# A change to a kernel

A Trainium2 kernel in raw Bass. Each change is traced through the code before it is run; then its result is given, and at the end why.

## The inputs

From the reference program:

~~~python
kernel_name = 'mk_vit_tower_cls_d1_tok_img1024_r4_911b40'
~~~

The reference program's inputs, by name, type and shape:

~~~text
x: float32 [32, 3, 256, 256]
cls_tok: float32 [1, 1, 256]
L0_tok_scharr: float32 [2, 1, 3, 3]
L0_attn_W1: float32 [256, 1024]
L0_attn_b1: float32 [1024]
L0_attn_W2: float32 [256, 256]
L0_attn_b2: float32 [256]
L0_attn_gamma: float32 [256]
L0_attn_beta: float32 [256]
L0_ffn_r1_w: float32 [128, 262]
L0_ffn_r1_b: float32 [128]
L0_ffn_r2_w: float32 [32, 128]
L0_ffn_w_up: float32 [32, 1024, 256]
L0_ffn_w_down: float32 [32, 256, 512]
L0_ffn_a_up: float32 [16, 256, 256]
L0_ffn_a_down: float32 [16, 256, 128]
~~~

## The kernel

This version passes the check below. Parts that the changes do not touch are left out, as marked.

~~~python
from contextlib import ExitStack
import numpy as np
import concourse.bass as bass
from concourse import mybir
P = 128
C3 = 3
D = 256
R = 256
S = R + 1
H = 16
DH = D // H
NE = 32
HID = 128
NST = 8
INTER = 512
AINTER = 128
# ... lines 17 to 20 left out
GRAY = (0.2989, 0.587, 0.114)
# ... lines 22 to 31 left out
CMV = CMK + 256
CBE = CMV + 512
CLE = CBE + 128
CIE = CLE + 128
# ... lines 36 to 43 left out
CBH = CP1 + 2
CRS = CBH + 128
CQM = CRS + 1
CE2 = CQM + 8
NC_ = CE2 + 2
def constants(nb):
# ... lines 50 to 67 left out
    c[:, CBE:CBE + 128] = e[:, None] == e[None, :]
    c[:, CLE:CLE + 128] = (e[:, None] == e[None, :]) & (ch[:, None] < ch[None, :])
# ... lines 70 to 84 left out
    c[:, CBH:CBH + 128] = -0.5 * c[:, CBE:CBE + 128]
# ... lines 86 to 88 left out
def build(nc, x, cls_rows, w1, b1uv, b1qk, w2, b2, gb, taps, r1w, r1s, r1b, r2w, wexp, consts, out,
          NB=32, CAP=321):
    f32, f32r, bf16, i32 = mybir.dt.float32, mybir.dt.float32r, mybir.dt.bfloat16, mybir.dt.int32
# ... lines 92 to 94 left out
    JN = NB // 4
    CH = JN * S
    ctx = ExitStack()
    with ctx:
# ... lines 99 to 101 left out
        def sem(name):
            assert name not in names
            names.add(name)
# ... lines 105 to 110 left out
        cst = sb("cst", [P, NC_])
        ident = cst[:, CI:CI + 128]
# ... lines 113 to 116 left out
        slot_token = sb("slot_token", [P, 3 * NE], i32)
# ... lines 118 to 146 left out
        ps_all = ctx.enter_context(nc.psum_tensor("ps_s", [P, 2, 2, 2, D], f32))
        ps_s = [ps_all[:, i] for i in range(2)]
# ... lines 149 to 180 left out
        with nc.Block() as block:
            loads = [
                (cst[:, :], consts), (w1f, w1.rearrange("(k p) n -> p k n", p=P)), (w2f, w2.rearrange("(k p) n -> p k n", p=P)),
# ... lines 184 to 211 left out
            def _(dve):
                tally = [0]
                def link(ins):
                    tally[0] += 1
                    ins.then_inc(su_dve, 1)
                    dve.wait_ge(su_dve, tally[0])
# ... lines 218 to 221 left out
                link(nc.vector.tensor_scalar(ve["z"][:, 0:1], mv["z"][:, 0, 1:2], LN_EPS, None, ALU.add))
# ... lines 223 to 225 left out
                for kt in range(2):
                    nc.vector.tensor_scalar(betaf[:, kt, :], ident, 0.0, gbf[:, 2 + kt:3 + kt], ALU.mult, ALU.add)
# ... lines 228 to 233 left out
                for dy in range(3):
                    for f in range(2):
                        shift = cst[0:3 * HB, CSH + 32 * dy:CSH + 32 * dy + 32]
# ... lines 237 to 239 left out
                        else:
                            last = nc.vector.scalar_tensor_tensor(band[:, f, :], shift, tap, band[:, f, :], ALU.mult, ALU.add)
# ... lines 242 to 246 left out
                nc.vector.tensor_tensor(uvp[:, 0, :], ps_f[1][:, :], b1uv_sb[:, :], ALU.add)
                link(nc.vector.tensor_tensor(bias2[:, :], ps_av[0][:, 0:256], b2f, ALU.add))
                dve.wait_ge(su_act, 1)
                for a in range(2):
                    nc.vector.tensor_scalar(kc[:, a, :], cst[:, CMK + 128 * a:CMK + 128 * a + 128], qkcf[:, 2 + a, 0:1], None, ALU.mult)
                    nc.vector.tensor_scalar(qc[:, a, :], cst[:, CQM:CQM + 8], qkcf[:, a, 0:1], None, ALU.mult)
                    nc.vector.tensor_scalar(bk4[:, 2 * a:2 * a + 2], b1qk_sb[:, 2:4], cst[:, CE2 + a:CE2 + a + 1], None, ALU.mult)
                dve.wait_ge(su_pool, 2)
                link(nc.vector.tensor_tensor(
                    vcf[0:96, :].rearrange("p (e c x) -> p e c x", e=2, c=8)[:, :, :, 0:DH],
                    cst[0:96, CMV:CMV + 512].rearrange("p (e c x) -> p e c x", e=2, c=8)[:, :, :, 0:DH],
# ... lines 258 to 262 left out
                nc.vector.tensor_scalar(r1st[:, :], r1st[:, :], cst[0:96, CRS:CRS + 1], None, ALU.mult)
                dve.wait_ge(su_act, 2)
                link(nc.vector.tensor_tensor(ccv[0:32, :].rearrange("p (h d) -> p h d", d=DH),
                                             uvc[0:32, 256:512].rearrange("p (h d) -> p h d", d=DH),
                                             sccf[0:32, :].unsqueeze(2).to_broadcast([32, H, DH]), ALU.mult))
            @block.tensor
            def _(pe):
# ... lines 270 to 274 left out
                for m in range(4):
                    for kt in range(2):
                        last = nc.tensor.matmul(ps_s[0][:, 0, 0, 32 * m:32 * m + 32], w1f[:, kt, 512 + 128 * m:640 + 128 * m],
# ... lines 278 to 289 left out
            def _(act):
                act.wait_ge(su_pe, 2)
                act.wait_ge(loaded, 16 * len(loads))
                for m in range(4):
                    nc.scalar.activation(qkcf[:, m, :], ps_s[0][:, 0, 0, 32 * m:32 * m + 32], ACT.Silu, bias=b1qk_sb[:, m:m + 1])
# ... lines 295 to 369 left out
        def _(pe):
# ... lines 371 to 387 left out
            def proj_qk(n, m, kind, unit):
# ... lines 389 to 391 left out
                for a in range(2):
                    col = 512 + 256 * kind + 128 * a
                    for kt in range(2):
                        last = mm3(bank(unit)[:, 256 * a:256 * a + 256],
                                   (w1s[:, 0, kt, col:col + 128], w1s[:, 1, kt, col:col + 128]),
# ... lines 397 to 416 left out
            def score(n, r, m, t):
# ... lines 418 to 421 left out
                for kt in range(2):
                    for j in range(4):
                        last = nc.tensor.matmul(ps_s[j // 2][:, j % 2, kt, :], k2[r % 2][32 * j:32 * j + 32, e, a, kt * 128:kt * 128 + 128],
# ... lines 425 to 519 left out
        def _(act):
            def body(n, r):
                a, b, c, d, e, gm = n + 2, n + 1, n, n - 1, n - 2, n + 3
                def silu_scores(t):
                    act.wait_ge(scores, 4 * c + t + 1)
                    wait(act, av_ps, 4 * (c - 1) + t + 1)
                    for i in range(2):
                        nc.scalar.activation(at[:, t, 2 * i:2 * i + 2, :, 0:R].rearrange("p j k q -> p (j k) q"),
                                             ps_s[i][:, :, :, :].rearrange("p j k q -> p (j k) q"), ACT.Silu).then_inc(attn, 1)
# ... lines 529 to 532 left out
                def silu_q():
                    act.wait_ge(qk_ps, 2 * b + 1)
                    for t in range(2):
                        last = nc.scalar.activation(q2[(r + 1) % 2][:, t, :], bank("B1")[:, 256 * t:256 * t + 256], ACT.Silu,
                                                    bias=b1qk_sb[:, t:t + 1])
                    last.then_inc(qk_act, 1)
                def silu_k():
                    act.wait_ge(qk_ps, 2 * b + 2)
                    for t in range(2):
                        for par in range(2):
                            last = nc.scalar.activation(k2[(r + 1) % 2][:, par, t, :], bank("B2")[:, 256 * t:256 * t + 256], ACT.Silu,
                                                        bias=bk4[:, 2 * par + t:2 * par + t + 1], scale=cst[:, CE2 + par:CE2 + par + 1])
# ... lines 545 to 574 left out
                if has(gm):
                    act.wait_ge(x_loaded, 32 * (gm + 1))
                    wait(act, gray_out, 16 * gm)
                    nc.scalar.activation(g[:, :, :], xb[:, :, 0, :], ACT.Copy,
                                         scale=float(np.float32(GRAY[0]) / 2)).then_inc(gray_a, 1)
# ... lines 580 to 614 left out
        def _(dve):
            def norm_stats(src, k, done_bn, done_stat, done_ve, eps, m):
# ... lines 617 to 623 left out
                if done_ve is not None:
                    nc.vector.tensor_scalar(ve[k][:, :], mv[k][:, :, 1], eps, None, ALU.add).then_inc(done_ve, 1)
# ... lines 626 to 633 left out
            def body(n, r):
                a, b, c, d, e, gm = n + 2, n + 1, n, n - 1, n - 2, n + 3
                def edges(hf):
# ... lines 637 to 639 left out
                    nc.vector.tensor_tensor(h0[:, hf, :], edge[:, hf, 0, :], edge[:, hf, 1, :], ALU.add).then_inc(h0_done, 1)
# ... lines 641 to 647 left out
                def biased(hf):
                    dve.wait_ge(uv_ps, 2 * b + hf + 1)
                    wait(dve, uv_act, 2 * b + hf - 1)
                    nc.vector.tensor_tensor(uvp[:, hf, :], bank(("B3", "B4")[hf])[:, :], b1uv_sb[:, :], ALU.add).then_inc(uv_sum, 1)
# ... lines 652 to 668 left out
                if has(gm):
                    dve.wait_ge(gray_a, gm + 1)
                    nc.vector.scalar_tensor_tensor(g[:, :, :], xb[:, :, 1, :], float(np.float32(GRAY[1]) / 2), g[:, :, :],
                                                   ALU.mult, ALU.add).then_inc(gray_sum, 1)
# ... lines 673 to 676 left out
                if has(gm):
                    dve.wait_ge(gray_sum, 2 * gm + 1)
                    nc.vector.scalar_tensor_tensor(g[:, :, :], xb[:, :, 2, :], float(np.float32(GRAY[2]) / 2), g[:, :, :],
                                                   ALU.mult, ALU.add).then_inc(gray_sum, 1)
                if has(d):
# ... lines 682 to 685 left out
                    nc.vector.tensor_tensor(h2[:, :, :], bank("D3")[:, :].rearrange("p (a q) -> p a q", a=2), h0b[(r - 1) % 4][:, :, :],
                                            ALU.add).then_inc(h2_done, 1)
# ... lines 688 to 704 left out
                if has(d):
# ... lines 706 to 710 left out
                    nc.vector.tensor_scalar(sq[:, :, 0:1], mv["x"][:, :, 1:2], float(D) / (D - 1), None, ALU.mult).then_inc(mean_sq, 1)
                    nc.vector.tensor_reduce(stats8[:, :, 2:3], xf[:, :, :], AX.X, ALU.min)
                    dve.wait_ge(mean_sq, d + 1)
                    nc.vector.tensor_tensor(sq[:, :, 1:2], sq[:, :, 1:2], mv["x"][:, :, 1:2], ALU.add).then_inc(var_sq, 1)
                if has(b):
                    biased(1)
                if has(d):
# ... lines 718 to 720 left out
                    for hf in range(2):
                        nc.vector.tensor_scalar(axf[:, hf, :], axf[:, hf, :], 1e-6, None, ALU.is_lt, ALU.add,
                                                accum_out=stats8[:, hf, 5:6])
                    dve.wait_ge(sq_root, d + 1)
                    nc.vector.tensor_copy(stats8[:, :, 1:2], sq[:, :, 0:1])
                    nc.vector.tensor_scalar(stats8[:, :, 4:5], sq[:, :, 1:2], float(D) ** 0.5, None, ALU.mult).then_inc(st_done, 1)
# ... lines 727 to 732 left out
        def _(pool):
# ... lines 734 to 736 left out
            def body(n, r):
# ... lines 738 to 747 left out
                if has(a):
                    pool.wait_ge(h0_done, 2 * a + 2)
                    wait(pool, h2_done, a - 3)
                    nc.gpsimd.tensor_tensor(h0b[(r + 2) % 4][:, :, :], h0[:, :, :],
                                            bias2[:, :].unsqueeze(1).to_broadcast([P, 2, D]), ALU.add).then_inc(h0b_done, 1)
# ... lines 753 to 797 left out
            def link(ins, value=None):
                tally[0] += 1
                assert value is None or value == tally[0], (value, tally[0])
                ins.then_inc(s, 1)
                eng.wait_ge(s, tally[0])
# ... lines 803 to 810 left out
        def tiles(k, n):
            return ps_s[k][:, :, :, :].rearrange("p a k q -> p (a k q)")[:, 0:n * NE].rearrange("p (t e) -> p t e", e=NE)
# ... lines 813 to 831 left out
        def _(dve):
# ... lines 833 to 837 left out
            nc.vector.tensor_tensor(clsr, h0[:, 1, :], bias2[:, :], ALU.add)
            dve.wait_ge(ct_pe, 1)
            link(nc.vector.tensor_tensor(y[B, 0, :].rearrange("p (c e d) -> p e c d", e=2, d=DH),
                                         ps_av[0][B, :].rearrange("p (e c x) -> p e c x", e=2, c=8)[:, :, :, 0:DH],
                                         ccv[B, :].rearrange("p (c e d) -> p e c d", e=2, d=DH), ALU.add))
# ... lines 843 to 845 left out
            link(nc.vector.tensor_scalar(ve["z"][B, 0:1], mv["z"][B, 0, 1:2], LN_EPS * S * S, None, ALU.add), 5)
# ... lines 847 to 853 left out
            link(nc.vector.tensor_tensor(h2[B, 0, :], ps_f[1][B, 0:256], clsr[B, :], ALU.add))
# ... lines 855 to 863 left out
            nc.vector.tensor_scalar(sq[B, 0, 0:1], mv["x"][B, 0, 1:2], float(D) / (D - 1), None, ALU.mult)
            link(nc.vector.tensor_tensor(sq[B, 0, 1:2], mv["x"][B, 0, 0:1], mv["x"][B, 0, 0:1], ALU.mult))
            link(nc.vector.tensor_tensor(sq[B, 0, 1:2], sq[B, 0, 1:2], mv["x"][B, 0, 1:2], ALU.add), SQ_)
            dve.wait_ge(ct_act, 1)
            link(nc.vector.tensor_scalar(axf[B, 0, :], axf[B, 0, :], 1e-6, None, ALU.is_lt, ALU.add, accum_out=stats8[B, 0, 5:6]))
            dve.wait_ge(ct_pool, 3)
            link(nc.vector.tensor_copy(stats8[B, 0, 1:2], sq[B, 0, 0:1]))
            link(nc.vector.tensor_scalar(stats8[B, 0, 4:5], sq[B, 0, 1:2], float(D) ** 0.5, None, ALU.mult), ST_)
            dve.wait_ge(ct_pe, 4)
            link(nc.vector.tensor_copy(xft[:, 0, :, 0:128], zps))
            dve.wait_ge(ct_pe, 5)
            nc.vector.tensor_tensor(xft[:, 1, :, 0:128], zps, xft[:, 0, :, 0:128].bitcast(f32), ALU.subtract)
            link(nc.vector.tensor_copy(stt[0:NST, 0:128], ps_av[0][0:NST, 0:128]), XT_)
            dve.wait_ge(ct_pe, 6)
            link(nc.vector.tensor_copy(pre_cls[:, :], ps_f[1][:, 256:384]), PRE_)
        @block.gpsimd
        def _(pool):
            pool.wait_ge(ct_dve, 5)
            nc.gpsimd.tensor_tensor(rs["z"][B, 0:1], ve["z"][B, 0:1], n05[B, 0:1], ALU.pow).then_inc(ct_pool, 1)
            pool.wait_ge(ct_dve, VH_)
            nc.gpsimd.tensor_scalar(ve["h"][B, 0:1], mv["h"][B, 0, 1:2], LN_EPS, None, ALU.add).then_inc(cls_var, 1)
            pool.wait_ge(cls_var, 1)
            nc.gpsimd.tensor_tensor(rs["h"][B, 0:1], ve["h"][B, 0:1], n05[B, 0:1], ALU.pow).then_inc(ct_pool, 1)
            pool.wait_ge(ct_dve, SQ_)
            nc.gpsimd.tensor_tensor(sq[B, 0, :], sq[B, 0, :], n05[B, 2:4], ALU.pow).then_inc(ct_pool, 1)
        @block.scalar
        def _(act):
            def gelu(c):
                act.wait_ge(hid_load[c], 16)
                nc.scalar.activation(hid[c][:, 0:TI * P], hid[c][:, 0:TI * P], ACT.Gelu, bias=r1b_c[:, 0:1]).then_inc(hid_act, 1)
            gelu(0)
            gelu(1)
            act.wait_ge(ct_dve, XF_)
            nc.scalar.activation(axf[B, 0, :], xf[B, 0, :], ACT.Abs).then_inc(ct_act, 1)
            gelu(2)
            gelu(3)
            act.wait_ge(ct_dve, PRE_)
            nc.scalar.activation(pre_cls[:, :], pre_cls[:, :], ACT.Gelu, bias=r1b_c[:, 0:1]).then_inc(hid_act, 1)
        @block.tensor
        def _(pe):
            def logits(c):
                pe.wait_ge(hid_act, c + 1)
                for i in range(TI):
                    q = 4 * i + c
                    nc.tensor.matmul(tiles(q // 32, 32)[:, q % 32, :], hid[c][:, i * P:(i + 1) * P], r2w_sb[:, :], start=True, stop=True)
            for t in range(4):
                last = nc.tensor.transpose(ps_av[0][B, 128 * t:128 * t + 128], clsav[:, t, :], ident)
            last.then_inc(ct_pe, 1)
            pe.wait_ge(ct_dve, Z_)
            for kt in range(2):
                last = nc.tensor.transpose(ps_f[0][:, 128 * kt:128 * kt + 128], z[:, 0, kt * 128:kt * 128 + 128], ident)
            last.then_inc(ct_pe, 1)
            logits(0)
            pe.wait_ge(ct_dve, ZT_)
            for kt in range(2):
                last = mm3(ps_f[1][:, 0:256], (zt[:, 0, kt, 0:128], zt[:, 1, kt, 0:128]), (w2s[:, 0, kt, :], w2s[:, 1, kt, :]), kt == 0, kt == 1)
            last.then_inc(ct_pe, 1)
            logits(1)
            pe.wait_ge(ct_dve, XF_)
            for kt in range(2):
                last = nc.tensor.transpose(ps_f[0][:, 128 * kt:128 * kt + 128], xf[:, 0, kt * 128:kt * 128 + 128], ident)
            last.then_inc(ct_pe, 1)
            pe.wait_ge(ct_dve, ST_)
            nc.tensor.transpose(ps_av[0][0:NST, 0:128], stats8[:, 0, :], ident).then_inc(ct_pe, 1)
            logits(2)
            pe.wait_ge(ct_dve, XT_)
            for kt in range(2):
                mm3(ps_f[1][:, 256:384], (r1ws[:, 0, kt, :], r1ws[:, 1, kt, :]), (xft[:, 0, kt, 0:128], xft[:, 1, kt, 0:128]), kt == 0, False)
            nc.tensor.matmul(ps_f[1][:, 256:384], r1st[:, :], stt[:, 0:128], start=False, stop=True).then_inc(ct_pe, 1)
            logits(3)
            pe.wait_ge(hid_act, 5)
            nc.tensor.matmul(ps_av[1][:, 0:NE], pre_cls[:, :], r2w_sb[:, :], start=True, stop=True)
        classes.close()
        ph1.close()
        WAU = 2 * 2 * INTER
        WDN = WAU + 2 * 2 * AINTER
        WCOL = WDN + 5 * D
        WMID = WDN // 2
        raw_stack = ExitStack()
        raw = [raw_stack.enter_context(nc.sbuf_tensor(f"raw{i}", [P, WCOL], f32)) for i in range(2)]
        up_load = [sem("up_load0"), sem("up_load1")]
        down_load = [sem("down_load0"), sem("down_load1")]
        router = ExitStack()
# ... lines 947 to 952 stand in the diff
        TINY = 2.0 ** -126
        ROUND = 1.5 * 2.0 ** 23
        H3 = 3 * NE
        pool_ = s2("shared", [P, 27712])
        def region(at_, shape, dt=f32):
            n = int(np.prod(shape[1:])) // (2 if dt == bf16 else 1)
            t = pool_[:, at_:at_ + n]
            t = t.bitcast(dt) if dt != f32 else t
            if len(shape) == 3:
                t = t.rearrange("p (a b) -> p a b", a=shape[1])
            return t
        Q32, Q16 = NQ * NE, NQ * NE // 2
        dlog, expd, rest, score_t = (region(Q32 * k, [P, NQ, NE]) for k in range(4))
        first, second, routed, sign_fs, hit, hit2 = (region(4 * Q32 + Q16 * k, [P, NQ, NE], bf16) for k in range(6))
        ex0 = 4 * Q32 + 6 * Q16
        score_e, cand_x, rank, weighed = (region(ex0 + CH * k, [P, CH]) for k in range(4))
        score_a = region(ex0 + 4 * CH, [P, SCA])
        junk_v, junk_a = weighed[:, 0:CH], rank[:, 0:SCA]
        picked = expd
        LO, HI, HP = NQ * P // 2, NQ * H3 // 2, NQ * 2 * H3 // 2
        at_lo = [region(LO * k, [P, NQ, P], bf16) for k in range(2)]
        at_hi = [region(2 * LO + HI * k, [P, NQ, H3], bf16) for k in range(2)]
        hi_pt = [region(2 * LO + 2 * HI + HP * k, [P, NQ, 2 * H3], bf16) for k in range(2)]
        assert ex0 + 4 * CH + SCA <= 27712 and 2 * LO + 2 * HI + 2 * HP <= 27712
        iota_b = s2("iota_b", [P, NE], bf16)
        iota_h = s2("iota_h", [P, H3], bf16)
        iota_l = s2("iota_l", [P, P], bf16)
        code2 = s2("code2", [P, NQ, 2], bf16)
        e_two = s2("e_two", [P, NQ, 2], bf16)
        hi_two = s2("hi_two", [P, 2, NQ, 2], bf16)
        lo_two = s2("lo_two", [P, 2, NQ, 2], bf16)
        top = s2("top", [P, NQ])
        gap = s2("gap", [P, NQ])
        gap_e = s2("gap_e", [P, NQ])
        den = s2("den", [P, NQ])
        pair = s2("pair", [P, NQ])
        who = s2("who", [P, 2, NQ])
        mine = s2("mine", [P, 2, NQ])
        ia = s2("ia", [P, 2, NQ], i32)
        ib = s2("ib", [P, 2, NQ], i32)
        slot1 = s2("slot1", [P, 2, NQ])
        slot_i = s2("slot_i", [P, 2, NQ], i32)
        vacant = s2("vacant", [P, H3])
# ... lines 996 to 1009 stand in the diff
        offset = s2("offset", [P, 1])
        groups = [(k, min(32, NT - 32 * k)) for k in range((NT + 31) // 32)]
        banks = [ps_av[0], ps_av[1], ps_f[0], ps_f[1]]
        iota_m = cst[:, CIE:CIE + NE].unsqueeze(1).to_broadcast([P, NQ, NE])
        se = score_e.rearrange("p (j s) -> p j s", s=S)
        def wide(t, n=NQ):
            return t.unsqueeze(2).to_broadcast([P, n, NE])
        def twos(t, w):
            return t.unsqueeze(2).to_broadcast([P, NQ, w // 2, 2])
        def row2(t, w):
            return t[:, :].rearrange("p (h z) -> p h z", z=2).unsqueeze(1).to_broadcast([P, NQ, w // 2, 2])
        def by2(t):
            return t.rearrange("p q (h z) -> p q h z", z=2)
        block_stack = ExitStack()
        block = block_stack.enter_context(nc.Block())
        rt_dve, d_ready, gap_ready, exp_done, gap_done, meta_ready, score_ready, clsk_ready = (sem(n) for n in (
            "rt_dve", "d_ready", "gap_ready", "exp_done", "gap_done", "meta_ready", "score_ready", "clsk_ready"))
        se_ps, secls_ps, se_act, se_ready, cand_set, counted, signs, totals, cut_set = (sem(n) for n in (
            "se_ps", "secls_ps", "se_act", "se_ready", "cand_set", "counted", "signs", "totals", "cut_set"))
        sign_done, x_act, x_dve, sum_ps, off_step, off_set, v_ready, kept_ready, vt_ps, vcls_ps = (sem(n) for n in (
            "sign_done", "x_act", "x_dve", "sum_ps", "off_step", "off_set", "v_ready", "kept_ready", "vt_ps", "vcls_ps"))
        hot_hi, hip_done, hot_done, inv_ps, meta_out = (sem(n) for n in ("hot_hi", "hip_done", "hot_done", "inv_ps", "meta_out"))
        @block.sync
        def _(sp):
            for m in range(2):
                sp.dma_start(raw[m][:, 0:WDN], wexp[m, :, 0:WDN]).then_inc(up_load[m], 16)
            sp.dma_start(raw[0][:, WDN:WCOL], wexp[0, :, WDN:WCOL]).then_inc(down_load[0], 16)
            sp.wait_ge(meta_ready, 1)
            for c in range(4):
                for hf in range(2):
                    sp.dma_start(by_image[c * JN:(c + 1) * JN, 1 + 128 * hf:129 + 128 * hf, D:ROW].rearrange("b p w -> p b w"),
                                 meta[:, 4 * hf + c:NT:8, :]).then_inc(meta_out, 16)
            sp.dma_start(by_image[:, 0, D:ROW], meta[B, NT, :]).then_inc(meta_out, 16)
            sp.wait_ge(meta_out, 144)
        @block.scalar
        def _(act):
            act.wait_ge(d_ready, 1)
            nc.scalar.activation(expd, dlog, ACT.Exp).then_inc(exp_done, 1)
            act.wait_ge(gap_ready, 1)
            nc.scalar.activation(gap_e[:, :], gap[:, :], ACT.Exp).then_inc(gap_done, 1)
            act.wait_ge(se_ps, 1)
            for b in range(2, 4):
# ... lines 1052 to 1072 stand in the diff
                    o, i = (t[:, 0:NT, 0:H3].rearrange("p (j f c) h -> p f j c h", f=2, c=4)[:, hf] for t in (hi_pt[k], at_hi[k]))
                    nc.scalar.activation(o, i, ACT.Copy, scale=cst[:, CP1 + hf:CP1 + hf + 1])
                nc.scalar.activation(hi_pt[k][:, NT, 0:H3], at_hi[k][:, NT, :], ACT.Copy, scale=0.0).then_inc(hip_done, 1)
        @block.tensor
        def _(pe):
            pe.wait_ge(score_ready, 1)
            for i in range(TI):
                last = nc.tensor.transpose(banks[i // 4][:, 128 * (i % 4):128 * (i % 4) + 128],
                                           score_t[:, 4 * i:4 * i + 4, :].rearrange("p c e -> p (c e)"), ident)
# ... lines 1082 to 1101 stand in the diff
                for i in range(half * TI // 2, (half + 1) * TI // 2):
                    at_ = S * (i // 2) + 1 + 128 * (i % 2)
                    last = nc.tensor.transpose(tiles(half, 32)[:, (4 * i) % 32:(4 * i) % 32 + 4, :].rearrange("p c e -> p (c e)"),
                                               weighed[:, at_:at_ + 128], ident)
                last.then_inc(vt_ps, 1)
            pe.wait_ge(kept_ready, 1)
            nc.tensor.matmul(ps_av[0][0:NB, 0:NE], clsk[:, 0:NB], cst[:, CBE:CBE + NE], start=True, stop=True).then_inc(vcls_ps, 1)
            cuts = (0, 33, NQ)
            for k in range(2):
                pe.wait_ge(hip_done, k + 1)
                for half in range(2):
                    pe.wait_ge(hot_done, 2 * k + half + 1)
                    for q in range(cuts[half], cuts[half + 1]):
                        last = nc.tensor.matmul(ps_f[0][:, 0:2 * H3], at_lo[k][:, q, :], hi_pt[k][:, q, :],
                                                start=k == 0 and q == 0, stop=k == 1 and q == NQ - 1)
            last.then_inc(inv_ps, 1)
        @block.vector
        def _(dve):
            tally = {}
            def link(ins, s=rt_dve):
                tally[s] = tally.get(s, 0) + 1
# ... lines 1123 to 1130 stand in the diff
            nc.vector.memset(mine[:, :, NT:NQ], 0.0)
            nc.vector.tensor_copy(iota_b[:, :], cst[:, CIE:CIE + NE])
            nc.vector.tensor_scalar(iota_h[:, :], cst[:, CIO:CIO + H3], -192.0, None, ALU.add)
            nc.vector.tensor_copy(iota_l[:, :], cst[:, CIO:CIO + P])
            link(nc.vector.tensor_copy(code2[:, :, :], cst[:, CTN:CTN + NQ].unsqueeze(2).to_broadcast([P, NQ, 2])))
            for k, n in groups:
                nc.vector.tensor_reduce(top[:, 32 * k:32 * k + n], tiles(k, n), AX.X, ALU.max)
            link(nc.vector.tensor_reduce(top[:, NT:NQ], ps_av[1][:, 0:NE], AX.X, ALU.max))
            for k, n in groups:
                nc.vector.tensor_tensor(dlog[:, 32 * k:32 * k + n, :], tiles(k, n), wide(top[:, 32 * k:32 * k + n], n), ALU.subtract)
            link(nc.vector.tensor_tensor(dlog[:, NT, :], ps_av[1][:, 0:NE], top[:, NT:NQ].to_broadcast([P, NE]), ALU.subtract), d_ready)
            link(nc.vector.scalar_tensor_tensor(hit, dlog, 0.0, iota_m, ALU.is_equal, ALU.mult))
            link(nc.vector.tensor_reduce(who[:, 0, :], hit, AX.X, ALU.min))
            link(nc.vector.tensor_copy(e_two[:, :, :], who[:, 0, :].unsqueeze(2).to_broadcast([P, NQ, 2])))
            link(nc.vector.tensor_tensor(by2(first), row2(iota_b, NE), twos(e_two[:, :, :], NE), ALU.is_equal))
            link(nc.vector.scalar_tensor_tensor(rest, first, -1e30, dlog, ALU.mult, ALU.add))
            link(nc.vector.tensor_reduce(gap[:, :], rest, AX.X, ALU.max), gap_ready)
            link(nc.vector.tensor_tensor(hit, rest, wide(gap[:, :]), ALU.is_equal))
            link(nc.vector.tensor_tensor(hit2, hit, iota_b[:, :].unsqueeze(1).to_broadcast([P, NQ, NE]), ALU.mult))
            link(nc.vector.tensor_reduce(who[:, 1, :], hit2, AX.X, ALU.min))
            link(nc.vector.tensor_copy(e_two[:, :, :], who[:, 1, :].unsqueeze(2).to_broadcast([P, NQ, 2])))
            link(nc.vector.tensor_tensor(by2(second), row2(iota_b, NE), twos(e_two[:, :, :], NE), ALU.is_equal))
            nc.vector.tensor_tensor(routed, first, second, ALU.add)
            dve.wait_ge(exp_done, 1)
            link(nc.vector.tensor_reduce(den[:, :], expd, AX.X, ALU.add))
            link(nc.vector.reciprocal(den[:, :], den[:, :]))
            link(nc.vector.tensor_tensor(expd, expd, wide(den[:, :]), ALU.mult))
            link(nc.vector.tensor_tensor(score_t, expd, routed, ALU.mult), score_ready)
            link(nc.vector.tensor_tensor(clsk[0:32, :].rearrange("p (c e) -> p c e", c=4),
                                         score_t[0:32, NT, :].unsqueeze(1).to_broadcast([32, 4, NE]),
                                         cst[0:32, CTK:CTK + 4].unsqueeze(2).to_broadcast([32, 4, NE]), ALU.mult), clsk_ready)
            dve.wait_ge(gap_done, 1)
            link(nc.vector.tensor_scalar(pair[:, :], gap_e[:, :], 1.0, None, ALU.add))
            link(nc.vector.reciprocal(pair[:, :], pair[:, :]))
            nc.vector.tensor_copy(meta[:, :, 0], pair[:, :])
            nc.vector.tensor_tensor(meta[:, :, 1], gap_e[:, :], pair[:, :], ALU.mult)
            link(nc.vector.tensor_scalar(meta[:, :, 2], who[:, 0, :], 64.0, None, ALU.add), meta_ready)
            nc.vector.tensor_tensor(sign_fs, first, second, ALU.subtract)
            dve.wait_ge(se_ps, 1)
            for b in range(2):
                last = nc.vector.tensor_copy(se[:, 2 * b:2 * b + 2, 1:S], banks[b][:, :].rearrange("p (j s) -> p j s", j=2))
            dve.wait_ge(secls_ps, 1)
# ... lines 1173 to 1197 stand in the diff
            for half in range(2):
                h0_, h1_ = half * CH // 2, (half + 1) * CH // 2
                link(nc.vector.scalar_tensor_tensor(weighed[:, h0_:h1_], rank[:, h0_:h1_], offset[:, 0:1], cand_x[:, h0_:h1_],
                                                    ALU.add, ALU.mult), v_ready)
            link(nc.vector.tensor_tensor(clsk[:, 0:NB].rearrange("p (c j) -> p c j", c=4),
                                         weighed.rearrange("p (j s) -> p j s", s=S)[:, :, 0].unsqueeze(1).to_broadcast([P, 4, JN]),
                                         cst[:, CTM:CTM + NB].rearrange("p (c j) -> p c j", c=4), ALU.mult), kept_ready)
            for g_, n in groups:
                dve.wait_ge(vt_ps, g_ + 1)
                q = slice(32 * g_, 32 * g_ + n)
                link(nc.vector.tensor_tensor(picked[:, q, :], tiles(g_, n), sign_fs[:, q, :], ALU.mult))
                nc.vector.tensor_reduce(mine[:, 0, q], picked[:, q, :], AX.X, ALU.max)
                nc.vector.tensor_reduce(mine[:, 1, q], picked[:, q, :], AX.X, ALU.min)
            dve.wait_ge(vcls_ps, 1)
            link(nc.vector.tensor_tensor(picked[0:NB, NT, :], ps_av[0][0:NB, 0:NE], sign_fs[0:NB, NT, :], ALU.mult))
            nc.vector.tensor_reduce(mine[0:NB, 0, NT:NQ], picked[0:NB, NT, :], AX.X, ALU.max)
            link(nc.vector.tensor_reduce(mine[0:NB, 1, NT:NQ], picked[0:NB, NT, :], AX.X, ALU.min))
            nc.vector.tensor_scalar(ia[:, 0, :], mine[:, 0, :], 1.0 / LEV, None, ALU.mult)
            nc.vector.tensor_scalar(ia[:, 1, :], mine[:, 1, :], -1.0 / LEV, None, ALU.mult)
            nc.vector.tensor_scalar(ib[:, 0, :], mine[:, 0, :], 2.0 ** 24, None, ALU.min)
            link(nc.vector.tensor_scalar(ib[:, 1, :], mine[:, 1, :], -2.0 ** 24, -1.0, ALU.max, ALU.mult))
            nc.vector.tensor_scalar(ia[:, :, :], ia[:, :, :], 15, None, ALU.arith_shift_right)
            link(nc.vector.tensor_scalar(ib[:, :, :], ib[:, :, :], LEV - 1, None, ALU.bitwise_and))
            link(nc.vector.tensor_tensor(slot1[:, :, :], ia[:, :, :], ib[:, :, :], ALU.add))
            link(nc.vector.scalar_tensor_tensor(slot_i[:, :, :], slot1[:, :, :], float(CAP), slot1[:, :, :], ALU.is_le, ALU.mult))
            nc.vector.tensor_scalar(ia[:, :, :], slot_i[:, :, :], 7, None, ALU.arith_shift_right)
            link(nc.vector.tensor_scalar(ib[:, :, :], slot_i[:, :, :], P - 1, None, ALU.bitwise_and))
            for k in range(2):
                nc.vector.scalar_tensor_tensor(hi_two[:, k, :, :], who[:, k, :].unsqueeze(2).to_broadcast([P, NQ, 2]), 3.0,
                                               ia[:, k, :].unsqueeze(2).to_broadcast([P, NQ, 2]), ALU.mult, ALU.add)
                last = nc.vector.tensor_copy(lo_two[:, k, :, :], ib[:, k, :].unsqueeze(2).to_broadcast([P, NQ, 2]))
            link(last)
            for k in range(2):
                link(nc.vector.tensor_tensor(by2(at_hi[k]), row2(iota_h, H3), twos(hi_two[:, k, :, :], H3), ALU.is_equal), hot_hi)
                nc.vector.tensor_tensor(by2(hi_pt[k][:, :, H3:2 * H3]), by2(at_hi[k]), twos(code2[:, :, :], H3), ALU.mult)
                for q0, q1 in ((0, 33), (33, NQ)):
                    nc.vector.tensor_tensor(by2(at_lo[k][:, q0:q1, :]), row2(iota_l, P)[:, q0:q1], twos(lo_two[:, k, :, :], P)[:, q0:q1],
                                            ALU.is_equal).then_inc(hot_done, 1)
            dve.wait_ge(inv_ps, 1)
            nc.vector.tensor_scalar(vacant[:, :], ps_f[0][:, H3:2 * H3], 0.0, None, ALU.is_equal)
            link(nc.vector.tensor_scalar(source[:, :], ps_f[0][:, H3:2 * H3], float(S), -float(S), ALU.mult, ALU.add))
            nc.vector.tensor_tensor(vacant[:, :], vacant[:, :], cst[:, CEM:CEM + H3], ALU.mult)
            link(nc.vector.tensor_tensor(source[:, :], source[:, :], ps_f[0][:, 0:H3], ALU.add))
            link(nc.vector.tensor_tensor(slot_token[:, :], source[:, :], vacant[:, :], ALU.add))
            link(nc.vector.memset(slot_token[0:1, 0:H3:3], NTOK))
        block_stack.close()
        router.close()
        CW = CAP + CAP % 2
        slot_tiles = [(s0, min(P, CW - s0)) for s0 in range(0, CW, P)]
        ST = len(slot_tiles)
        experts = ExitStack()
        def s3(name, shape, dt=f32):
            return experts.enter_context(nc.sbuf_tensor(name, shape, dt))
        whi = [s3(f"whi{i}", [P, WCOL], f32r) for i in range(2)]
        wlo = [s3(f"wlo{i}", [P, WCOL], f32r) for i in range(2)]
        xe = [s3(f"xe{i}", [P, ST, ROW]) for i in range(2)]
        xet = [s3(f"xet{i}", [P, 2, 2, CW], f32r) for i in range(2)]
        hs = [s3(f"hs{i}", [P, 2, 5, CW], f32r) for i in range(2)]
        sg = [s3(f"sg{i}", [P, CW]) for i in range(2)]
        hm = [s3(f"hm{i}", [P, CW]) for i in range(2)]
        ye = [s3(f"ye{i}", [P, ST, D]) for i in range(2)]
        weight = [s3(f"weight{i}", [P, ST]) for i in range(2)]
        is0 = [s3(f"is0{i}", [P, ST]) for i in range(2)]
        wd = [s3(f"wd{i}", [P, ST]) for i in range(2)]
        xe_load = [sem("xe_load0"), sem("xe_load1")]
        w_hi_up, w_hi_dn, w_lo_up, w_lo_dn, xet_ps, xet_hi, xet_done = (sem(n) for n in ("w_hi_up", "w_hi_dn", "w_lo_up", "w_lo_dn", "xet_ps", "xet_hi", "xet_done"))
        up_ps, gate_act, h_done, h_hi, h_lo, down_ps, ye_done = (sem(n) for n in ("up_ps", "gate_act", "h_done", "h_hi", "h_lo", "down_ps", "ye_done"))
        w_part, w_ready, added, tail_clear = (sem(n) for n in ("w_part", "w_ready", "added", "tail_clear"))
        UPP, DNP = 4, 2
        WPC = WDN // UPP
        up_piece = [(WPC * i, WPC * i + WPC) for i in range(UPP)]
        dn_piece = [(WDN + 640 * i, WDN + 640 * i + 640) for i in range(DNP)]
        def there(m):
            return not isinstance(m, int) or 0 <= m < NE
        def expert_steps(eng, body):
            for n in range(-1, 4):
                body(n, n % 2)
            with eng.Fori(0, (NE - 8) // 2) as i:
                for k in range(2):
                    body(i * 2 + (4 + k), k)
# ... lines 1278 to 1299 left out
        def _(pe):
            def up(n, r, j):
# ... lines 1302 to 1307 left out
                for part in range(2):
                    for kt in range(2):
                        if j < 4:
                            col = kt * 1024 + part * INTER + j * 128
                        else:
                            col = WAU + kt * 2 * AINTER + part * AINTER
                        last = mm3(ps_s[b][:, part, :, :].rearrange("p k q -> p (k q)")[:, 0:CW],
                                   (whi[r][:, col:col + 128], wlo[r][:, col:col + 128]),
                                   (xet[r][:, 0, kt, :], xet[r][:, 1, kt, :]), kt == 0, kt == 1)
                last.then_inc(up_ps, 1)
            def down(m, r, st):
# ... lines 1319 to 1327 left out
                for j in range(5):
                    col = WDN + j * D
                    last = mm3(ps_av[(ST * r + st) % 2][0:w, 0:D], (hs[r][:, 0, j, s0:s0 + w], hs[r][:, 1, j, s0:s0 + w]),
                               (whi[r][:, col:col + D], wlo[r][:, col:col + D]), j == 0, j == 4)
# ... lines 1332 to 1357 left out
        def _(act):
            def gate(n, r, j):
# ... lines 1360 to 1362 left out
                nc.scalar.activation(sg[b][:, :], ps_s[b][:, 0, :, :].rearrange("p k q -> p (k q)")[:, 0:CW], ACT.Silu).then_inc(gate_act, 1)
# ... lines 1364 to 1379 left out
            def weigh(m, r, st):
# ... lines 1381 to 1387 left out
                nc.scalar.activation(ye[r][0:w, st, :], ps_av[(ST * r + st) % 2][0:w, 0:D], ACT.Copy,
                                     scale=weight[r][0:w, st:st + 1]).then_inc(ye_done, 1)
# ... lines 1390 to 1420 left out
        def _(dve):
            def hidden(n, r, j):
# ... lines 1423 to 1427 left out
                o = ps_s[b][:, 1, :, :].rearrange("p k q -> p (k q)")[:, 0:CW]
# ... lines 1429 to 1445 left out
            def row_weight(m, r):
                dve.wait_ge(xe_load[r], load_count(m, r, 16 * ST))
                wait(dve, ye_done, ST * (m - 1))
                mine = cst[:, CIO + m:CIO + m + 1] if isinstance(m, int) else cst[:, bass.ds(m + CIO, 1)]
# ... lines 1450 to 1452 left out
                nc.vector.tensor_tensor(weight[r][:, :], is0[r][:, :], wd[r][:, :], ALU.add).then_inc(w_ready, 1)
# ... lines 1454 to 1488 left out
        def _(pool):
# ... lines 1490 to 1507 left out
            for m in range(NE):
                gather(m + 2)
                wait(pool, added, 16 * ST * m)
                for st, (s0, w) in enumerate(slot_tiles):
                    pool.wait_ge(ye_done, ST * m + st + 1)
                    nc.gpsimd.indirect_dma_start(
                        out=out, out_offset=bass.IndirectOffsetOnAxis(ap=slot_token[0:w, 3 * m + st:3 * m + st + 1], axis=0),
                        in_=ye[m % 2][0:w, st, :], in_offset=None, bounds_check=last_row, oob_is_err=True,
                        compute_op=ALU.add).then_inc(added, 16)
# ... lines 1517 to 1539 left out
def kernel(x, cls_tok, L0_tok_scharr, L0_attn_W1, L0_attn_b1, L0_attn_W2, L0_attn_b2, L0_attn_gamma, L0_attn_beta,
# ... lines 1541 to 1553 left out
    build(nc, *args, NB=nb, CAP=int(CAP_FACTOR * nb * S / NE))
    r = run_bass_kernel_spmd(nc, [arrays], core_ids=[0])
    return r.results[0]["out_rows"][0:nb * S].reshape(nb, S, D)
~~~

## The check

Each version is built for the chip and then run in the instruction-level simulator with its race detector on. The run must end, and the outputs must be finite and agree with the reference within bounds. A version can fail by a data race, a semaphore race, a deadlock, NaN or inf, wrong values, a read of memory that it has not written, or a refusal by the build. The simulator fills memory that was never written with NaN and refuses most reads of bytes that still belong to an earlier tile.

## Change 1, to the kernel above

~~~diff
--- before.py
+++ after.py
@@ -947,6 +947,7 @@
         def s2(name, shape, dt=f32):
             return router.enter_context(nc.sbuf_tensor(name, shape, dt))
         BITS = 30
+        TURNS = BITS // 2
         SCV = 1048
         SCA = CH - SCV
         LEV = 1 << 15
@@ -996,14 +997,14 @@
         source = s2("source", [P, H3])
         meta = s2("meta", [P, NQ, ROW - D])
         clsk = s2("clsk", [P, P])
-        bits = s2("bits", [P, BITS], i32)
+        bits = s2("bits", [P, 3 * TURNS], i32)
         cut = s2("cut", [P, 1], i32)
-        cand = s2("cand", [P, 1], i32)
-        base = s2("base", [P, 1], i32)
+        cand = s2("cand", [P, 3], i32)
+        takef = s2("takef", [P, 3])
         takei = s2("takei", [P, 1], i32)
         cutf = s2("cutf", [P, 1])
-        cnt = s2("cnt", [P, 2])
-        cnt_a = s2("cnt_a", [P, 2])
+        cnt = s2("cnt", [P, 4])
+        cnt_a = s2("cnt_a", [P, 4])
         big_c = s2("big_c", [P, 2])
         one_c = s2("one_c", [P, 1])
         above_n = s2("above_n", [P, 2])
@@ -1052,21 +1053,23 @@
                 last = nc.scalar.activation(se[:, 2 * b:2 * b + 2, 1:S], banks[b][:, :].rearrange("p (j s) -> p j s", j=2), ACT.Copy)
             last.then_inc(se_act, 1)
             act.wait_ge(se_ready, 1)
-            for b in range(BITS - 1):
+            for b in range(TURNS - 1):
                 act.wait_ge(cand_set, b + 1)
-                nc.scalar.activation(junk_a, score_a, ACT.Sign, bias=cand[:, 0:1].bitcast(f32), scale=-1.0,
-                                     accum_out=cnt_a[:, 0:1]).then_inc(signs, 1)
+                for v in range(3):
+                    last = nc.scalar.activation(junk_a, score_a, ACT.Sign, bias=cand[:, v:v + 1].bitcast(f32), scale=-1.0,
+                                                accum_out=cnt_a[:, v:v + 1])
+                last.then_inc(signs, 1)
             act.wait_ge(cut_set, 1)
             nc.scalar.activation(weighed[:, SCV:CH], score_e[:, SCV:CH], ACT.Sign, bias=cutf[:, 0:1], scale=-1.0).then_inc(sign_done, 1)
             act.wait_ge(sign_done, 1)
             nc.scalar.activation(cand_x[:, SCV:CH], weighed[:, SCV:CH], ACT.Relu, bias=one_c[:, 0:1], scale=-float(LEV - 1),
-                                 accum_out=cnt_a[:, 1:2]).then_inc(x_act, 1)
+                                 accum_out=cnt_a[:, 3:4]).then_inc(x_act, 1)
             act.wait_ge(sum_ps, 1)
-            nc.scalar.activation(above_n[:, 0:1], ps_s[1][:, 0, 0, 2:3], ACT.Identity, bias=big_c[:, 0:1], scale=1.0 / LEV).then_inc(off_step, 1)
+            nc.scalar.activation(above_n[:, 0:1], ps_s[1][:, 0, 0, 5:6], ACT.Identity, bias=big_c[:, 0:1], scale=1.0 / LEV).then_inc(off_step, 1)
             act.wait_ge(off_step, 1)
             nc.scalar.activation(above_n[:, 1:2], above_n[:, 0:1], ACT.Identity, bias=big_c[:, 1:2]).then_inc(off_step, 1)
             act.wait_ge(off_step, 2)
-            nc.scalar.activation(offset[:, :], ps_s[1][:, 0, 0, 1:2], ACT.Identity, bias=above_n[:, 1:2]).then_inc(off_set, 1)
+            nc.scalar.activation(offset[:, :], ps_s[1][:, 0, 0, 4:5], ACT.Identity, bias=above_n[:, 1:2]).then_inc(off_set, 1)
             for k in range(2):
                 act.wait_ge(hot_hi, k + 1)
                 for hf in range(2):
@@ -1082,20 +1085,20 @@
             last.then_inc(se_ps, 1)
             pe.wait_ge(clsk_ready, 1)
             nc.tensor.matmul(ps_s[0][:, 0, 0, 0:JN], clsk[0:32, :], cst[0:32, CTJ:CTJ + JN], start=True, stop=True).then_inc(secls_ps, 1)
-            tot = ps_s[1][:, 0, 0, 0:1]
-            for b in range(BITS - 1):
+            tot = ps_s[1][:, 0, 0, 0:3]
+            for b in range(TURNS - 1):
                 pe.wait_ge(signs, b + 1)
-                nc.tensor.matmul(tot, cst[:, CBH:CBH + 128], cnt_a[:, 0:1], start=True, stop=False)
+                nc.tensor.matmul(tot, cst[:, CBH:CBH + 128], cnt_a[:, 0:3], start=True, stop=False)
                 pe.wait_ge(counted, b + 1)
-                nc.tensor.matmul(tot, cst[:, CBE:CBE + 128], cnt[:, 0:1], start=False, stop=True).then_inc(totals, 1)
-            pe.wait_ge(counted, BITS)
-            nc.tensor.matmul(tot, cst[:, CBE:CBE + 128], cnt[:, 0:1], start=True, stop=True).then_inc(totals, 1)
+                nc.tensor.matmul(tot, cst[:, CBE:CBE + 128], cnt[:, 0:3], start=False, stop=True).then_inc(totals, 1)
+            pe.wait_ge(counted, TURNS)
+            nc.tensor.matmul(tot, cst[:, CBE:CBE + 128], cnt[:, 0:3], start=True, stop=True).then_inc(totals, 1)
             pe.wait_ge(x_act, 1)
             pe.wait_ge(x_dve, 1)
-            for col, w in ((2, CBE), (1, CLE)):
+            for col, w in ((5, CBE), (4, CLE)):
                 o = ps_s[1][:, 0, 0, col:col + 1]
-                nc.tensor.matmul(o, cst[:, w:w + 128], cnt_a[:, 1:2], start=True, stop=False)
-                last = nc.tensor.matmul(o, cst[:, w:w + 128], cnt[:, 1:2], start=False, stop=True)
+                nc.tensor.matmul(o, cst[:, w:w + 128], cnt_a[:, 3:4], start=True, stop=False)
+                last = nc.tensor.matmul(o, cst[:, w:w + 128], cnt[:, 3:4], start=False, stop=True)
             last.then_inc(sum_ps, 1)
             for half in range(2):
                 pe.wait_ge(v_ready, half + 1)
@@ -1123,8 +1126,9 @@
                 ins.then_inc(s, 1)
                 dve.wait_ge(s, tally[s])
             nc.vector.memset(cut[:, :], 0)
-            for b in range(BITS):
-                nc.vector.memset(bits[:, b:b + 1], 1 << (BITS - 1 - b))
+            for b in range(TURNS):
+                for v in range(3):
+                    nc.vector.memset(bits[:, 3 * b + v:3 * b + v + 1], (v + 1) << (BITS - 2 - 2 * b))
             nc.vector.memset(big_c[:, 0:1], ROUND)
             nc.vector.memset(big_c[:, 1:2], -ROUND)
             nc.vector.memset(one_c[:, :], 1.0)
@@ -1173,25 +1177,25 @@
             link(nc.vector.tensor_copy(se[:, :, 0], ps_s[0][:, 0, 0, 0:JN]))
             dve.wait_ge(se_act, 1)
             nc.vector.tensor_scalar(score_a.bitcast(i32), score_e[:, SCV:CH].bitcast(i32), 1, None, ALU.bitwise_or).then_inc(se_ready, 1)
-            link(nc.vector.tensor_copy(cand[:, :], bits[:, 0:1]), cand_set)
-            for b in range(BITS):
-                n = SCV if b < BITS - 1 else CH
-                nc.vector.tensor_scalar(junk_v[:, 0:n], score_e[:, 0:n], cand[:, 0:1].bitcast(f32), None, ALU.is_ge, ALU.add,
-                                        accum_out=cnt[:, 0:1]).then_inc(counted, 1)
-                if b > 0:
-                    link(nc.vector.tensor_tensor(cut[:, :], cut[:, :], takei[:, :], ALU.bitwise_or))
-                if b < BITS - 1:
-                    link(nc.vector.tensor_tensor(base[:, :], cut[:, :], bits[:, b + 1:b + 2], ALU.bitwise_or))
+            link(nc.vector.tensor_copy(cand[:, :], bits[:, 0:3]), cand_set)
+            for b in range(TURNS):
+                n = SCV if b < TURNS - 1 else CH
+                for v in range(3):
+                    last = nc.vector.tensor_scalar(junk_v[:, 0:n], score_e[:, 0:n], cand[:, v:v + 1].bitcast(f32), None, ALU.is_ge, ALU.add,
+                                                   accum_out=cnt[:, v:v + 1])
+                last.then_inc(counted, 1)
                 dve.wait_ge(totals, b + 1)
-                need = float(CAP) - (0.5 * 4 * SCA if b < BITS - 1 else 0.0)
-                link(nc.vector.tensor_scalar(takei[:, :], ps_s[1][:, 0, 0, 0:1], need, float(1 << (BITS - 1 - b)), ALU.is_ge, ALU.mult))
-                if b < BITS - 1:
-                    link(nc.vector.tensor_tensor(cand[:, :], base[:, :], takei[:, :], ALU.bitwise_or), cand_set)
-            link(nc.vector.tensor_tensor(cut[:, :], cut[:, :], takei[:, :], ALU.bitwise_or))
+                need = float(CAP) - (0.5 * 4 * SCA if b < TURNS - 1 else 0.0)
+                link(nc.vector.tensor_scalar(takef[:, :], ps_s[1][:, 0, 0, 0:3], need, float(1 << (BITS - 2 - 2 * b)), ALU.is_ge, ALU.mult))
+                link(nc.vector.tensor_tensor(takef[:, 0:1], takef[:, 0:1], takef[:, 1:2], ALU.add))
+                link(nc.vector.tensor_tensor(takei[:, :], takef[:, 0:1], takef[:, 2:3], ALU.add))
+                link(nc.vector.tensor_tensor(cut[:, :], cut[:, :], takei[:, :], ALU.bitwise_or))
+                if b < TURNS - 1:
+                    link(nc.vector.tensor_tensor(cand[:, :], cut[:, 0:1].to_broadcast([P, 3]), bits[:, 3 * b + 3:3 * b + 6], ALU.bitwise_or), cand_set)
             link(nc.vector.tensor_scalar(cutf[:, :], cut[:, :].bitcast(f32), TINY, None, ALU.max), cut_set)
             link(nc.vector.tensor_scalar(cand_x[:, 0:SCV], score_e[:, 0:SCV], cutf[:, 0:1], float(LEV - 1), ALU.is_gt, ALU.mult))
             link(nc.vector.scalar_tensor_tensor(cand_x[:, 0:SCV], score_e[:, 0:SCV], cutf[:, 0:1], cand_x[:, 0:SCV], ALU.is_ge, ALU.add,
-                                                accum_out=cnt[:, 1:2]), x_dve)
+                                                accum_out=cnt[:, 3:4]), x_dve)
             dve.wait_ge(x_act, 1)
             link(nc.vector.tensor_tensor_scan(rank, cand_x, cand_x, 0.0, ALU.add, ALU.bypass))
             dve.wait_ge(off_set, 1)
~~~

### Trace

1. The hunks in order.
 - `TURNS = BITS // 2` = 15.
 - `bits` becomes [P, 45]. `cand` becomes [P, 3]. `base` goes and `takef` [P, 3] is new. `cnt` and `cnt_a` become [P, 4].
 - Scalar engine: 14 turns of three Sign activations into `junk_a` and `cnt_a[:, v:v+1]`, with one `signs` increment per turn. The Relu sum moves to `cnt_a[:, 3:4]`, and the PSUM reads move to columns 5 and 4.
 - Tensor engine: `tot` is three columns wide, there are 14 + 1 turns, and the sums go to columns 5 and 4.
 - Vector engine: 45 memsets of `bits`, three counts per turn into `junk_v` and `cnt`, then the `takef`, `takei`, `cut` and `cand` chain. The last count goes to `cnt[:, 3:4]`.

2. Search arithmetic. `bits` at 3b+v is (v+1) << (28 - 2b).
 - Turn 0 gives 2^28, 2·2^28 and 3·2^28. Turn 7 gives 1, 2, 3 << 14. Turn 14 gives 1, 2, 3.
 - Together the turns cover bits 29 to 0, as the 30 old steps did. Each memset value is at most 3·2^28, which is exact in fp32 and inside int32.
 - The `cand` slice `3 * b + 3:3 * b + 6` at b=13 is 42:45, the last three columns. The index closes.

3. Does the sum of takes give the right digit? Each `takef[v]` is 0 or 2^(28-2b).
 - The counts do not rise with v, so k passing thresholds sum to k·2^(28-2b), k in 0..3.
 - The first add puts columns 0 and 1 in column 0. The second adds column 2 into int32 `takei`. All values are small multiples of a power of two, so fp32 holds them exactly.
 - `cut` has zeros in those two bits, so `bitwise_or` inserts the digit. The Trainium skill says that bitwise operations act on raw bits (the page on DVE scalar operands, raw-bit mode).
 - The largest candidate is 0x3FFFFFFF, a finite float below 2, so no candidate is NaN.

4. Can a score tie in the scalar engine's half? `score_a` has its low bit set by `bitwise_or` with 1.
 - The last turn using Sign is b=13, whose step is 4, so all its candidates are multiples of 4 and the difference is never zero. Comparing the odd value then agrees with comparing the original value.
 - Turn 14 uses `n = CH` on the vector engine alone, with `need = CAP`. For the earlier turns, -0.5 times the sign sum is greater-count minus 2·SCA over four partitions, and `need` subtracts `0.5 * 4 * SCA`. This is the same for all three columns.

5. Semaphore counts.
 - `cand_set`: 1 at the start plus one for b=0..13 = 15. The scalar engine waits for 1..14.
 - `signs`: 14, with waits for 1..14. `counted`: 15, with waits for 1..14 and then `TURNS` = 15.
 - `totals`: 14 + 1 = 15, with vector waits for 1..15. No wait lacks an increment and no cycle appears: the first candidates are set before the first counts.

6. Does one increment on `last` cover all three counts? The vector and scalar queues are strict FIFO by the Trainium skill. The old code relies on the same cover where `last.then_inc(se_act, 1)` follows two activations. The three accumulator outputs go to separate columns. The matmul reads `cnt_a[:, 0:3]` after `signs` and `cnt[:, 0:3]` after `counted`. Columns 0..2 are all written by then.

7. Reuse across turns.
 - `cnt` at turn b+1 is rewritten after the vector engine's `dve.wait_ge(totals, b + 1)`, so the matmul has read it.
 - `cnt_a` is rewritten after `cand_set` b+2, which follows that same total.
 - `cand` is rewritten after `totals` b+1, which needed `signs` b+1, so all three activations have read it. The vector reads of `cand` precede `counted`, which the total also needed.
 - `tot` for turn b+1 starts after `signs` b+2, which follows the linked read into `takef`. For turn 14 the tensor engine waits only on `counted` = 15, but that increment stands after turn 13's linked read. This closes.

8. PSUM bits. `tot`, column 4 and column 5 share the first bank of `ps_s[1]`.
 - Each group is start then stop in issue order, with no second group opened in between, so a clear never cuts a partial sum.
 - Columns 5 and 4 are written after `x_dve`, when column 0:3 has been read. The scalar engine reads 5 (CBE total) and then 4 (CLE prefix), matching the old roles of 2 and 1. `sum_ps` orders both reads. The half=1 transposes into the same bank wait for `v_ready` 2, which comes after `off_set`.

9. The new vector chain: does any read lack a wait? The `takef` compare, first add, second add, `cut` or and `cand` or are each inside `link`, which waits on their own increment. A read therefore follows the completed write. `cut` is current before `cand` reads it. After turn 14, `cut` is already updated, so the dropped final or is not missing.

10. The three counts inside a turn all write `junk_v[:, 0:n]` with no wait between, and the three activations all write `junk_a`. Is this a race?
 - Nobody reads these bytes. The operations of each trio are on one engine, and its queue is FIFO. The skill's account of DRAIN makes the next vector operation follow the previous pipe flush, while its warning concerns a read after a write.
 - None of the three reads the previous one's output: they read `score_e` or `score_a`, and `cand`. `junk_a` (rank) and `junk_v` (weighed) are disjoint regions.
 - The Trainium skill does not say outright that two same-engine writes land in order without a wait, so a detector that asks for a wait would object here. This remains the open point.
 - Against later writers: scalar writes `weighed[:, SCV:CH]` after `cut_set`, behind turn 14's count. `rank` is rewritten by the scan after `x_act`, behind every Sign.

11. Operand legality. The bias and scalar operands are [P, 1] int32 slices bitcast to f32, as before. `cut[:, 0:1].to_broadcast([P, 3])` has the form already used with `top[:, NT:NQ]`. The matmul is plain fp32 with 3 moving columns. The fp32-to-int32 output has a counterpart in `slot_i`. Growth is 21 words, 84 bytes per partition. The total cannot be formed from the printed lines.

12. Weighing. The arithmetic, counts, cross-engine orders and columns all close. The riskiest new access is the repeated unlinked write of `junk_v` and `junk_a` on one engine; it rests on FIFO order, with no reader of the bytes. The forecast is a pass, with a data race report as the residual risk.

Verdict before the run: it passes the check (chance of passing: 77 in 100).

### Result

The version failed with a data race.

~~~text
RaceCondition: Single-core race (core 0)
WRITE(shared) without proper synchronization with prior op WRITE(shared) which is DVE instruction #1883, but this WRITE is only synchronized with DVE instructions through #1882.
Prior Instruction I-6430 : DVE TensorScalarPtr wait:S[cand_set]>=1 out=[dt.float32@shared_set+20728:[[27712, 128], [1, 1048]], dt.float32@cnt_set:[[4, 128], [1, 1]]] in=[dt.float32@shared_set+14560:[[27712, 128], [1, 1048]], dt.float32@cand_set:[[3, 128], [1, 1]]] op0=AluOpType.is_ge reverse0=False op1=AluOpType.add reverse1=False apply_transpose=False is_tensor_scalar_addr=False is_scalar_tensor_tensor=False is_tensor_tensor_scan=False negate_second_output=False 
Current Instruction I-6431 : DVE TensorScalarPtr out=[dt.float32@shared_set+20728:[[27712, 128], [1, 1048]], dt.float32@cnt_set+1:[[4, 128], [1, 1]]] in=[dt.float32@shared_set+14560:[[27712, 128], [1, 1048]], dt.float32@cand_set+1:[[3, 128], [1, 1]]] op0=AluOpType.is_ge reverse0=False op1=AluOpType.add reverse1=False apply_transpose=False is_tensor_scalar_addr=False is_scalar_tensor_tensor=False is_tensor_tensor_scan=False negate_second_output=False 
~~~

## Trying a fix

Step 10 found it: I-6430 and I-6431 are the turn-0 counts v=0 and v=1, both writing `junk_v` at shared_set+20728, and I-6431 is ordered only through #1882. A repair needs a wait between the counts, and likewise between the three `junk_a` writes.

~~~diff
--- before.py
+++ after.py
@@ -1057,7 +1057,7 @@
                 act.wait_ge(cand_set, b + 1)
                 for v in range(3):
-                    last = nc.scalar.activation(junk_a, score_a, ACT.Sign, bias=cand[:, v:v + 1].bitcast(f32), scale=-1.0,
-                                                accum_out=cnt_a[:, v:v + 1])
-                last.then_inc(signs, 1)
+                    nc.scalar.activation(junk_a, score_a, ACT.Sign, bias=cand[:, v:v + 1].bitcast(f32), scale=-1.0,
+                                         accum_out=cnt_a[:, v:v + 1]).then_inc(signs, 1)
+                    act.wait_ge(signs, 3 * b + v + 1)
             act.wait_ge(cut_set, 1)
             nc.scalar.activation(weighed[:, SCV:CH], score_e[:, SCV:CH], ACT.Sign, bias=cutf[:, 0:1], scale=-1.0).then_inc(sign_done, 1)
@@ -1088,5 +1088,5 @@
             tot = ps_s[1][:, 0, 0, 0:3]
             for b in range(TURNS - 1):
-                pe.wait_ge(signs, b + 1)
+                pe.wait_ge(signs, 3 * b + 3)
                 nc.tensor.matmul(tot, cst[:, CBH:CBH + 128], cnt_a[:, 0:3], start=True, stop=False)
                 pe.wait_ge(counted, b + 1)
@@ -1184,4 +1184,6 @@
                     last = nc.vector.tensor_scalar(junk_v[:, 0:n], score_e[:, 0:n], cand[:, v:v + 1].bitcast(f32), None, ALU.is_ge, ALU.add,
                                                    accum_out=cnt[:, v:v + 1])
+                    if v < 2:
+                        link(last)
                 last.then_inc(counted, 1)
                 dve.wait_ge(totals, b + 1)
~~~

Each count now follows the completed count before it: `link` orders v=0 and v=1 on the vector engine, and `totals` orders the next turn. `signs` rises by three per turn to 42, and the tensor engine waits for 3b+3, so its counts close. No space is added and `counted` keeps its 15. A fault that the race hid, in the new digit chain, is the remaining risk, and a small one. Chance of passing: 90 in 100.

The patched version passed the check.

The patched version passed, but was not run on a chip. The pass bears out that this race stopped the failing version and that the digit chain holds; no run tested the `junk_a` hunk alone. The patch removes the race and keeps the three-candidate search. Only the scalar engine's wait after v=2 is more than needed: it repeats what `cand_set` and `cut_set` already order. Waits are not the only repair, as the text before the patch has it: separate junk bytes for each of the three would also end the overlap.

## Why change 1 failed

The deciding rule is the message's own: on the vector engine a write over bytes that the same engine wrote before needs synchronization, and queue order is not enough. In the passing kernel each turn had one count and at most one Sign, and `dve.wait_ge(totals, b + 1)` stood between one turn's count and the next.

A chip would likely not be harmed (not run): no instruction reads the junk bytes before a later ordered write replaces them.

The trace in hindsight. Step 10 left this pair of writes open, and step 12 then forecast a pass, resting on FIFO order and the lack of a reader. Step 10 also leaned on DRAIN, yet the Trainium skill's VectorE page calls it a start-to-start gap, not a data-visibility fence, and says that an operation that is not held starts earlier. The printed code gave the hint: `link` makes the vector engine wait for its own increment before dependent work.

Step 11 miscounted. The growth is 15 + 2 - 1 + 3 + 2 + 2 = 23 words, 92 bytes per partition, not 21 and 84. This has no bearing on the result.

To carry over. When one instruction per turn becomes several with a single increment on the last, check every output of the group, discarded ones included, for shared bytes: on the vector or scalar engine this race detector reports unordered same-engine write-after-write even when nothing reads them.
